# A change to a kernel

A Trainium2 kernel in Tile for eight cores. Each change is traced through the code before it is run; then its result is given, and at the end why.

## The inputs

From the reference program:

~~~python
kernel_name = 'mk_xattn_ffn_d2_seqx_r4_84fd2f'
~~~

The reference program's inputs, by name, type and shape, before any split over the cores:

~~~text
x: bfloat16 [8, 256, 256]
ctx_1024: bfloat16 [8, 256, 256]
L0_xattn_ifgate_w: bfloat16 [16, 768]
L0_xattn_ifgate_b: bfloat16 [16]
L0_xattn_outnorm_w: bfloat16 [256]
L0_ffn_w1: bfloat16 [1024, 256]
L0_ffn_b1: bfloat16 [1024]
L0_ffn_w2: bfloat16 [256, 1024]
L0_ffn_b2: bfloat16 [256]
L1_ffn_Wg: bfloat16 [256, 8]
L1_ffn_bg: bfloat16 [8]
L1_ffn_W1: bfloat16 [8, 256, 1024]
L1_ffn_b1: bfloat16 [8, 1024]
L1_ffn_W2: bfloat16 [8, 1024, 256]
L1_ffn_b2: bfloat16 [8, 256]
~~~

## The kernel

This version passes the check below. Parts that the changes do not touch are left out, as marked.

~~~python
import numpy as np
from contextlib import ExitStack
from concourse import bass, mybir
from concourse.masks import make_identity
F32 = mybir.dt.float32
BF = mybir.dt.bfloat16
H16 = mybir.dt.float16
ACT = mybir.ActivationFunctionType
OP = mybir.AluOpType
AX = mybir.AxisListType
MESH = ("core_a", "core_b", "hbm")
NEG = -30000.0
MAGIC = 1536.0
LOGF = float(np.log(np.float32(1.0 - 10 * 1e-8)))
SC = float(1.0 / np.sqrt(32.0))
LNEXP = "natural_log_exp_and_others"
def input_shard_spec():
    return {"x": (MESH, None, None), "ctx_1024": (MESH, None, None)}
def kernel(tc, ins, outs):
    nc = tc.nc
    V, S, T, G, Y = nc.vector, nc.scalar, nc.tensor, nc.gpsimd, nc.sync
    out = outs[0]
    with ExitStack() as es:
        cst = es.enter_context(tc.tile_pool(name="cst", bufs=1))
        wrk = es.enter_context(tc.tile_pool(name="wrk", bufs=1))
        rot = es.enter_context(tc.tile_pool(name="rot", bufs=2))
        psm = es.enter_context(tc.tile_pool(name="psm", bufs=6, space=bass.MemoryType.PSUM))
        psp = es.enter_context(tc.tile_pool(name="psp", bufs=2, space=bass.MemoryType.PSUM))
        def bank(dt=F32, pool=None):
            n = 512 if dt == F32 else 1024
            return (pool or psm).tile([128, n], dt, tag="b", name="bk")
        def pbank(dt=F32):
            return bank(dt, psp)
        def after(inst):
            return tc.issue_after(getattr(inst, "ins", inst))
        acl = S.preload_act_table_set(LNEXP)
        x_in = cst.tile([128, 2, 256], BF, name="x_in")
        cx = cst.tile([128, 2, 258], BF, name="cx")
        ifw = cst.tile([128, 768], BF, name="ifw")
        V.memset(ifw[:].bitcast(F32), 0.0)
        ifb = cst.tile([1, 16], BF, name="ifb")
        w1n = cst.tile([128, 8, 256], BF, name="w1n")
        rows = cst.tile([1, 2, 256], BF, name="rows")
        w2n = cst.tile([128, 2, 1024], BF, name="w2n")
        b1r = cst.tile([128, 1024], BF, name="b1r")
        wg = cst.tile([128, 2, 8], BF, name="wg")
        bg = cst.tile([1, 8], BF, name="bg")
        mb1 = cst.tile([128, 8, 8], BF, name="mb1")
        mb2 = cst.tile([128, 256], BF, name="mb2")
        W1 = cst.tile([128, 8, 2, 1024], BF, name="W1")
        W2 = cst.tile([128, 8, 8, 256], BF, name="W2")
# ... lines 52 to 64 left out
        ms.enter_context(tc.manual_schedule(engines={mybir.EngineType.PE, mybir.EngineType.Activation, mybir.EngineType.DVE, mybir.EngineType.Pool}))
        onesf = cst.tile([128, 128], F32, name="onesf")
        V.memset(onesf[:], 1.0)
        onesb = cst.tile([1, 128], BF, name="onesb")
        V.memset(onesb[:], 1.0)
        idf = cst.tile([128, 128], F32, name="idf")
        G.affine_select(out=idf[:], in_=onesf[:], pattern=[[-1, 128]], base=0, channel_multiplier=1,
                        compare_op=OP.is_equal, fill=0.0)
        idb = cst.tile([128, 128], BF, name="idb")
        V.tensor_copy(idb[:], idf[:])
        utri = cst.tile([128, 128], H16, name="utri")
        G.affine_select(out=utri[:], in_=onesf[:], pattern=[[1, 128]], base=0, channel_multiplier=-1,
                        compare_op=OP.is_ge, fill=0.0)
        def cbias(v, name):
            t = cst.tile([128, 1], F32, name=name)
            V.memset(t[:], v)
            return t
        e5 = cbias(1e-5, "e5")
        e10 = cbias(1e-10, "e10")
        one1 = cbias(1.0, "one1")
        mg15 = cbias(-15.0, "mg15")
        KS = float(np.sqrt(32e-6))
        ebd = cbias(5e-5 / SC * KS, "ebd")
        ebm = cbias(float(-np.log(SC)), "ebm")
        idh = cst.tile([128, 128], H16, name="idh")
        V.tensor_copy(idh[:], idf[:])
        onesh = cst.tile([128, 128], H16, name="onesh")
        V.tensor_copy(onesh[:], onesf[:])
        onesB = cst.tile([128, 128], BF, name="onesB")
        V.tensor_copy(onesB[:], onesf[:])
        nid = cst.tile([128, 128], H16, name="nid")
        V.tensor_scalar(out=nid[:], in0=idf[:], scalar1=-1.0, scalar2=None, op0=OP.mult)
        sel = cst.tile([128, 8], H16, name="sel")
        V.tensor_tensor(out=sel[:], in0=idh[:, 0:8], in1=idh[:, 64:72], op=OP.add)
        gspT = wrk.tile([128, 256], H16, name="gspT")
        G.memset(gspT[:].bitcast(F32), 0.0)
        Gt = wrk.tile([128, 256], H16, name="Gt")
        G.memset(Gt[:].bitcast(F32), 0.0)
        kZ = cst.tile([128, 8, 256], BF, name="kZ")
        G.memset(kZ[:].rearrange("p a b -> p (a b)").bitcast(F32), 0.0)
        mk = cst.tile([128, 256], H16, name="mk")
        G.memset(mk[:].bitcast(F32), 0.0)
        G.affine_select(out=mk[:], in_=mk[:], pattern=[[1, 256]], base=0, channel_multiplier=-1,
                        compare_op=OP.is_ge, fill=NEG)
        nbig = cst.tile([8, 256], F32, name="nbig")
        G.memset(nbig[:], -3e38)
        va = cst.tile([128, 2, 8, 33], BF, name="va")
        G.memset(va[:, :, :, 32:33], 1.0)
        G.tensor_copy(va[:, :, :, 0:32], cx[:, :, 0:256].rearrange("p n (h d) -> p n h d", h=8))
        iar = wrk.tile([128, 256], BF, name="iar")
# ... lines 115 to 118 left out
        gwb = wrk.tile([128, 2, 128], BF, name="gwb")
        G.memset(gwb[:].rearrange("p a b -> p (a b)").bitcast(F32), 0.0)
        dti = cst.tile([128, 256], F32, name="dti")
# ... lines 122 to 131 left out
        def small(nm, n=1, dt=F32):
            return wrk.tile([128, n], dt, name=nm)
        fq = []
        def fill(n=1):
            for _ in range(n):
                if fq:
                    fq.pop(0)()
        class N:
            pass
        def ternary(wn, nm_, dstv):
            fl = wn[:].rearrange("p a b -> p (a b)")
            o = N()
            o.be = cst.tile([128, 1], F32, name=nm_ + "be")
            o.ib = cst.tile([128, 1], F32, name=nm_ + "ib")
            def p1():
                o.ter = rot.tile([128, 2, 2048], BF, tag="ter", name="ter", bufs=1)
                ab_ = o.ter[:, 0]
                U16 = mybir.dt.uint16
                V.tensor_scalar(out=ab_.bitcast(U16), in0=fl.bitcast(U16), scalar1=0x7FFF, scalar2=None, op0=OP.bitwise_and)
                pt = pbank()
                for q in range(4):
                    T.matmul(pt[:], lhsT=onesB[:], rhs=ab_[:, q * 512:(q + 1) * 512], start=(q == 0), stop=(q == 3))
                jk = rot.tile([128, 512], BF, tag="jk", name="jk", bufs=1)
                S.activation(out=jk[:], in_=pt[:], func=ACT.Copy, accum_out=o.be[:])
            def p2():
                V.tensor_scalar(out=o.be[:], in0=o.be[:], scalar1=1.0 / 262144.0, scalar2=1e-5, op0=OP.mult, op1=OP.max)
                V.reciprocal(o.ib[:], o.be[:])
            def p3():
                V.tensor_scalar(out=o.ter[:, 0], in0=fl, scalar1=o.ib[:], scalar2=192.0, op0=OP.mult, op1=OP.add)
            def p4():
                V.tensor_scalar(out=o.ter[:, 1], in0=o.ter[:, 0], scalar1=193.0, scalar2=191.0, op0=OP.min, op1=OP.max)
            fq.extend([p1, p2, p3, p4])
            for q in range(4):
                def p5(q=q):
                    pt = pbank(BF)
                    for j in range(4):
                        T.transpose(pt[:, j * 128:(j + 1) * 128], o.ter[:, 1, dstv[0](q, j)], idb[:])
                    d = dstv[1](q)
                    if q % 2:
                        S.activation(out=d, in_=pt[:, 0:512], func=ACT.Copy, bias=-192.0)
                    else:
                        V.tensor_scalar(out=d, in0=pt[:, 0:512], scalar1=-192.0, scalar2=None, op0=OP.add)
                fq.append(p5)
            return o
        w1T = cst.tile([128, 2, 1024], BF, name="w1T")
        w2T = cst.tile([128, 8, 256], BF, name="w2T")
        gain = cst.tile([128, 256], F32, name="gain")
        b2b = cst.tile([128, 256], F32, name="b2b")
        def frows():
            pb = pbank()
            T.matmul(pb[:, :], lhsT=onesb[:], rhs=rows[:].rearrange("o a b -> o (a b)"), start=True, stop=True)
            S.activation(out=gain[:], in_=pb[:, 0:256], func=ACT.Identity, bias=one1[:])
            S.copy(b2b[:], pb[:, 256:512])
        def i1(q, j):
            k, f = q // 2, (q % 2) * 4 + j
            return slice(f * 256 + k * 128, f * 256 + k * 128 + 128)
        def i2(q, j):
            ft, dh = q * 2 + j // 2, j % 2
            return slice(dh * 1024 + ft * 128, dh * 1024 + ft * 128 + 128)
        t1 = ternary(w1n, "w1", (i1, lambda q: w1T[:, q // 2, (q % 2) * 512:(q % 2) * 512 + 512]))
        fq.append(frows)
        kf = cst.tile([128, 2, 256], BF, name="kf")
        dec = cst.tile([128, 256], F32, name="dec")
        cT = cst.tile([128, 2, 256], BF, name="cT")
        cTf = cT[:].rearrange("p a b -> p (a b)")
        pk = cst.tile([128, 512], F32, name="pk")
        def k1():
            V.tensor_scalar(out=pk[:], in0=cTf, scalar1=0.0, scalar2=None, op0=OP.max)
            S.activation(out=dec[:], in_=dti[:], func=ACT.Exp, scale=LOGF)
            S.activation(out=pk[:], in_=pk[:], func=ACT.Ln, bias=one1[:], scale=1.0)
            G.affine_select(out=dec[:], in_=dec[:], pattern=[[1, 256]], base=0, channel_multiplier=-1,
                            compare_op=OP.is_ge, fill=0.0)
        def k2():
            V.scalar_tensor_tensor(out=pk[:], in0=cTf, scalar=0.0, in1=pk[:], op0=OP.min, op1=OP.add)
            S.activation(out=kf[:].rearrange("p a b -> p (a b)"), in_=pk[:], func=ACT.Exp, scale=5.0)
        fq.extend([k1, k2])
        t2 = ternary(w2n, "w2", (i2, lambda q: w2T[:, q * 2:(q + 1) * 2, :].rearrange("p a b -> p (a b)")))
        mvA = wrk.tile([128, 2, 2], F32, name="mvA")
        stA = wrk.tile([128, 2, 6], F32, name="stA")
        xn = wrk.tile([128, 2, 256], BF, name="xnA")
# ... lines 212 to 215 left out
        rsA = small("rsA", 2)
        S.activation(out=rsA[:], in_=mvA[:, :, 1], func=ACT.Ln, bias=e5[:], scale=1.0)
        S.activation(out=rsA[:], in_=rsA[:], func=ACT.Exp, scale=-0.5)
        pw = pbank(BF)
        for k in range(6):
            T.transpose(pw[:, k * 128:(k + 1) * 128], ifw[:, k * 128:(k + 1) * 128], idb[:])
        ifT = cst.tile([128, 6, 16], BF, name="ifT")
        S.copy(ifT[:], pw[:, 0:768].rearrange("p (k g) -> p k g", k=6)[:, :, 0:16])
# ... lines 224 to 227 left out
        for t in range(2):
            V.tensor_scalar(out=xn[:, t, :], in0=x_in[:, t, :], scalar1=mvA[:, t, 0:1], scalar2=rsA[:, t:t + 1], op0=OP.subtract, op1=OP.mult)
        S.copy(cTf, pc[:, 0:512])
        pq = bank(BF)
        for t in range(2):
            for c in range(2):
                T.transpose(pq[:, c * 256 + t * 128:c * 256 + t * 128 + 128], xn[:, t, c * 128:(c + 1) * 128], idb[:])
        qT = wrk.tile([128, 2, 256], BF, name="qT")
        V.tensor_copy(qT[:].rearrange("p a b -> p (a b)"), pq[:, 0:512])
        pg = pbank()
        for t in range(2):
            sl = slice(t * 128, (t + 1) * 128)
            o = pg[:, t * 16:t * 16 + 16]
            T.matmul(o, lhsT=onesb[:], rhs=ifb[:], start=True, stop=False)
# ... lines 242 to 245 left out
        r = wrk.tile([128, 2, 16], F32, name="r")
        S.activation(out=r[:].rearrange("p a b -> p (a b)"), in_=pg[:, 0:32], func=ACT.Exp, scale=2.0 / 15.0)
        V.tensor_scalar(out=r[:], in0=r[:], scalar1=1.0, scalar2=None, op0=OP.add)
        V.reciprocal(r[:], r[:])
        ef = wrk.tile([128, 2, 8], F32, name="ef")
        S.activation(out=ef[:], in_=r[:, :, 8:16], func=ACT.Exp, scale=30.0, bias=mg15[:])
        L = wrk.tile([128, 2, 8], F32, name="L")
        S.activation(out=L[:], in_=ef[:], func=ACT.Ln, bias=one1[:], scale=1.0)
        ig = wrk.tile([128, 2, 8], F32, name="ig")
        V.tensor_scalar(out=ig[:], in0=r[:, :, 0:8], scalar1=-30.0, scalar2=15.0, op0=OP.mult, op1=OP.add)
        def kz(p, eng):
            src = pc[p * 32:p * 32 + 32, 0:512].rearrange("q (c s) -> q c s", c=2)
            dst = kZ[p * 32:p * 32 + 32].rearrange("q (c h) s -> q c h s", c=2)[:, :, p, :]
            (S.copy if eng is S else V.tensor_copy)(dst, src)
        kz(0, V)
        kz(1, S)
        Lh = wrk.tile([128, 2, 2, 8], H16, name="Lh")
        V.tensor_copy(Lh[:, 0], L[:])
        V.tensor_tensor(out=Lh[:, 1], in0=L[:], in1=Lh[:, 0], op=OP.subtract)
        kz(2, V)
        kz(3, S)
        pcs = pbank()
        for i in range(2):
            T.matmul(pcs[:, 0:8], lhsT=utri[:], rhs=Lh[:, i, 0, :], start=(i == 0), stop=(i == 1))
        for i in range(2):
            T.matmul(pcs[:, 8:16], lhsT=onesh[:], rhs=Lh[:, i, 0, :], start=(i == 0), stop=False)
        for i in range(2):
            T.matmul(pcs[:, 8:16], lhsT=utri[:], rhs=Lh[:, i, 1, :], start=False, stop=(i == 1))
        gs = wrk.tile([128, 2, 8], F32, name="gs")
        V.tensor_tensor(out=gs[:].rearrange("p a b -> p (a b)"), in0=ig[:].rearrange("p a b -> p (a b)"), in1=pcs[:, 0:16], op=OP.add)
        pgt = pbank()
        for t in range(2):
            T.transpose(pgt[0:8, t * 128:(t + 1) * 128], gs[:, t, :], idf[:])
        V.tensor_tensor_scan(out=Gt[0:8, :], data0=pgt[0:8, 0:256], data1=nbig[:], initial=-3e38, op0=OP.max, op1=OP.max)
        S.copy(gspT[0:8, :], pgt[0:8, 0:256])
        V.tensor_tensor(out=gspT[64:72, :], in0=pgt[0:8, 0:256], in1=gspT[0:8, :], op=OP.subtract)
        csb = wrk.tile([128, 2, 8], F32, name="csb")
        S.copy(csb[:].rearrange("p a b -> p (a b)"), pcs[:, 0:16])
        groups = [([0, 1], 0), ([2, 3], 0), ([4, 5], 0), ([6, 7], 0), ([0, 1, 2, 3], 1), ([4, 5, 6, 7], 1)]
        scs = []
        for gi, (heads, s) in enumerate(groups):
# ... lines 287 to 291 left out
            sc = wrk.tile([128, 512], BF, name=f"sc{gi}")
            if gi % 2 == 0:
                S.copy(sc[:], psc[:])
            else:
                V.tensor_copy(sc[:], psc[:])
            scs.append(sc)
        args = []
        for gi, (heads, s) in enumerate(groups):
            pa = bank()
            w = 256 if s == 0 else 128
            nh = len(heads)
            av = pa[:].rearrange("p (h w) -> p h w", w=w)
            T.matmul(av, lhsT=idh[:], rhs=mk[:, 0:w].unsqueeze(1).to_broadcast([128, nh, w]), start=True, stop=False)
            T.matmul(av, lhsT=gspT[:, s * 128:(s + 1) * 128],
                     rhs=sel[:, heads[0]:heads[-1] + 1].unsqueeze(2).to_broadcast([128, nh, w]), start=False, stop=False)
            args.append(av)
        sTs = []
        for gi, (heads, s) in enumerate(groups):
            w = 256 if s == 0 else 128
            for i, h in enumerate(heads):
                T.matmul(args[gi][:, i, :], lhsT=nid[:, h:h + 1].to_broadcast([128, 128]), rhs=Gt[:, 256 - w:256], start=False, stop=(i == len(heads) - 1))
            D = rot.tile([128, 512], BF, tag="D", name="D", bufs=3)
            S.activation(out=D[:], in_=args[gi].rearrange("p h w -> p (h w)"), func=ACT.Exp)
            sT = wrk.tile([128, len(heads), w], BF, name=f"sT{gi}")
            V.tensor_tensor(out=sT[:].rearrange("p a b -> p (a b)"), in0=scs[gi][:], in1=D[:], op=OP.mult)
            sTs.append(sT)
        pgn = pbank(H16)
        for t in range(2):
            T.transpose(pgn[:, t * 128:(t + 1) * 128], Gt[:, t * 128:(t + 1) * 128], idh[:])
        nm = wrk.tile([128, 2, 8], F32, name="nm")
        V.tensor_tensor(out=nm[:], in0=csb[:], in1=pgn[:, 0:256].rearrange("p (a b) -> p a b", a=2)[:, :, 0:8], op=OP.subtract)
        em = wrk.tile([128, 2, 8], F32, name="em")
        S.activation(out=em[:], in_=nm[:], func=ACT.Exp, bias=ebm[:], scale=1.0)
        fill(9)
        x1 = wrk.tile([128, 2, 256], F32, name="x1")
# ... lines 327 to 335 left out
        sq = wrk.tile([128, 2, 8, 32], F32, name="sqA")
        og = wrk.tile([128, 2, 8, 32], F32, name="ogA")
        d = wrk.tile([128, 2, 8], F32, name="dA")
        ss = wrk.tile([128, 2, 8], F32, name="ssA")
        for t in range(2):
            pv = pvs[t]
            S.activation(out=sq[:, t], in_=pv[:, :, 0:32], func=ACT.Square)
            V.scalar_tensor_tensor(out=d[:, t], in0=pv[:, :, 32], scalar=-1.0, in1=em[:, t, :], op0=OP.mult, op1=OP.max)
            V.tensor_tensor(out=d[:, t], in0=d[:, t], in1=pv[:, :, 32], op=OP.max)
        S.activation(out=d[:], in_=d[:], func=ACT.Square, scale=KS, bias=ebd[:])
        for t in range(2):
            V.tensor_reduce(out=ss[:, t], in_=sq[:, t], axis=AX.X, op=OP.add)
        V.tensor_tensor(out=ss[:], in0=ss[:], in1=d[:], op=OP.add)
        S.activation(out=ss[:], in_=ss[:], func=ACT.Ln, scale=1.0 / 32.0)
        S.activation(out=ss[:], in_=ss[:], func=ACT.Exp, scale=-0.5)
        for t in range(2):
            V.tensor_tensor(out=og[:, t], in0=pvs[t][:, :, 0:32], in1=gain[:].rearrange("p (h d) -> p h d", d=32), op=OP.mult)
        for t in range(2):
            V.tensor_tensor(out=og[:, t], in0=og[:, t], in1=ss[:, t].unsqueeze(2).to_broadcast([128, 8, 32]), op=OP.mult)
            V.tensor_tensor(out=x1[:, t, :], in0=og[:, t].rearrange("p h d -> p (h d)"), in1=x_in[:, t, :], op=OP.add)
        def stats2(x, nm):
            st = wrk.tile([128, 2, 6], F32, name=nm + "st")
            mv = wrk.tile([128, 2, 2], F32, name=nm + "mv")
            for t in range(2):
                V.bn_stats(out=st[:, t, :], in_=x[:, t, :])
            for t in range(2):
                V.bn_aggr(out=mv[:, t, :], in_=st[:, t, :])
            return mv
        x1b = wrk.tile([128, 2, 256], F32, name="x1b")
        xc = wrk.tile([128, 2, 256], F32, name="xc")
        MB, cB, kB, ab, iab, icB, lnB = (wrk.tile([128, 2], F32, name=n) for n in ("MB", "cB", "kB", "abB", "iab", "icB", "lnB"))
        q1 = wrk.tile([128, 2, 256], H16, name="q1")
        q1T = wrk.tile([128, 2, 2, 128], BF, name="q1T")
# ... lines 369 to 371 left out
        S.activation(out=lnB[:], in_=mv[:, :, 1], func=ACT.Ln, scale=1.0 + 1e-5, bias=e10[:])
        S.activation(out=icB[:], in_=lnB[:], func=ACT.Exp, scale=0.5)
        S.activation(out=cB[:], in_=lnB[:], func=ACT.Exp, scale=-0.5)
        gpre = S.preload_act_table_set("gelu_and_others") if False else None
        for t in range(2):
            V.tensor_scalar(out=xc[:, t, :], in0=x1[:, t, :], scalar1=mv[:, t, 0:1], scalar2=None, op0=OP.subtract)
        for t in range(2):
            V.tensor_reduce(out=MB[:, t:t + 1], in_=xc[:, t, :], axis=AX.X, op=OP.max, apply_absolute_value=True)
        V.tensor_scalar(out=MB[:], in0=MB[:], scalar1=1e-10, scalar2=1.0 / 127.0, op0=OP.max, op1=OP.mult)
# ... lines 381 to 383 left out
        V.scalar_tensor_tensor(out=iab[:], in0=kB[:], scalar=t1.ib[:], in1=icB[:], op0=OP.mult, op1=OP.mult)
        V.scalar_tensor_tensor(out=ab[:], in0=MB[:], scalar=t1.be[:], in1=cB[:], op0=OP.mult, op1=OP.mult)
        p1 = bank(H16)
# ... lines 387 to 395 left out
        V.tensor_tensor(out=iar[64:65, :], in0=pr[0:1, 0:256], in1=iar[0:1, :], op=OP.subtract)
        hh = wrk.tile([128, 2, 1024], F32, name="hh")
        am = wrk.tile([128, 2, 2], F32, name="am")
        sqa = wrk.tile([128, 2, 2], F32, name="sqa")
        phs = []
        for t in range(2):
            for n in range(2):
                ph = bank()
                for k in range(2):
                    T.matmul(ph[:], lhsT=q1T[:, t, k, :], rhs=w1T[:, k, n * 512:(n + 1) * 512], start=(k == 0), stop=False)
                phs.append(ph)
        for t in range(2):
            for n in range(2):
                T.matmul(phs[t * 2 + n][:], lhsT=iar[:, t * 128:(t + 1) * 128], rhs=b1r[:, n * 512:(n + 1) * 512], start=False, stop=True)
        for t in range(2):
            for n in range(2):
                hv = hh[:, t, n * 512:(n + 1) * 512]
                S.activation(out=hv, in_=phs[t * 2 + n][:], func=ACT.Gelu, scale=ab[:, t:t + 1])
                V.tensor_reduce(out=am[:, t, n:n + 1], in_=hv, axis=AX.X, op=OP.max, apply_absolute_value=True)
        M2, s2, c2, k2_, ab2 = (wrk.tile([128, 2], F32, name=n) for n in ("M2", "s2", "c2", "k2", "ab2"))
        q2 = wrk.tile([128, 2, 1024], H16, name="q2")
        x2 = wrk.tile([128, 2, 256], F32, name="x2")
        q2T = wrk.tile([128, 2, 8, 128], BF, name="q2T")
        fill(100)
        jkb = wrk.tile([128, 1024], BF, name="jkb")
        for t in range(2):
            S.activation(out=jkb[:], in_=hh[:, t, :], func=ACT.Square, accum_out=s2[:, t:t + 1])
        S.preload_act_table_set(LNEXP)
        S.activation(out=c2[:], in_=s2[:], func=ACT.Ln, scale=1.0 / 1024.0, bias=e5[:])
        S.activation(out=c2[:], in_=c2[:], func=ACT.Exp, scale=-0.5)
        V.tensor_tensor(out=M2[:], in0=am[:, :, 0], in1=am[:, :, 1], op=OP.max)
        V.tensor_scalar(out=M2[:], in0=M2[:], scalar1=float(1e-5 * np.sqrt(1e-5)), scalar2=1.0 / 127.0, op0=OP.max, op1=OP.mult)
        V.reciprocal(k2_[:], M2[:])
        p2s = []
        for t in range(2):
            V.tensor_scalar(out=q2[:, t], in0=hh[:, t], scalar1=k2_[:, t:t + 1], scalar2=MAGIC, op0=OP.mult, op1=OP.add)
            p2 = bank(H16)
            for j in range(8):
                T.transpose(p2[:, j * 128:(j + 1) * 128], q2[:, t, j * 128:(j + 1) * 128], idh[:])
            p2s.append(p2)
        for t in range(2):
            S.activation(out=q2T[:, t, 4:8].rearrange("p a b -> p (a b)"), in_=p2s[t][:, 512:1024], func=ACT.Copy, bias=-MAGIC)
            V.tensor_scalar(out=q2T[:, t, 0:4].rearrange("p a b -> p (a b)"), in0=p2s[t][:, 0:512], scalar1=-MAGIC, scalar2=None, op0=OP.add)
        V.scalar_tensor_tensor(out=ab2[:], in0=M2[:], scalar=t2.be[:], in1=c2[:], op0=OP.mult, op1=OP.mult)
        pys = []
        for t in range(2):
# ... lines 442 to 445 left out
        for t in range(2):
            V.scalar_tensor_tensor(out=x2[:, t, :], in0=pys[t][:, 0:256], scalar=ab2[:, t:t + 1], in1=x1b[:, t, :],
                                   op0=OP.mult, op1=OP.add)
        qf = wrk.tile([128, 2, 2, 128], BF, name="qf")
        rs_ = small("rsC", 2)
        x3 = wrk.tile([128, 2, 256], F32, name="x3")
        mv = stats2(x2, "C")
        S.activation(out=rs_[:], in_=mv[:, :, 1], func=ACT.Ln, bias=e5[:], scale=1.0)
        S.activation(out=rs_[:], in_=rs_[:], func=ACT.Exp, scale=-0.5)
        pp = wrk.tile([128, 2, 256], F32, name="pp")
        mm = wrk.tile([128, 2, 256], F32, name="mm")
        qn = wrk.tile([128, 2, 256], BF, name="qn")
# ... lines 458 to 465 left out
        for t in range(2):
# ... lines 467 to 469 left out
            if t == 0:
                V.tensor_copy(qf[:, t].rearrange("p a b -> p (a b)"), pqc[:, 0:256])
            else:
                S.copy(qf[:, t].rearrange("p a b -> p (a b)"), pqc[:, 0:256])
        p0s, C0s, pos = [], [], []
        for t in range(2):
# ... lines 476 to 479 left out
            C0 = wrk.tile([128, 256], BF, name=f"C0{t}")
# ... lines 481 to 486 left out
        for t in range(2):
            po = bank()
            for s in range(t + 1):
                T.matmul(po[:, 0:257], lhsT=C0s[t][:, s * 128:(s + 1) * 128], rhs=cx[:, s, 0:257], start=(s == 0), stop=(s == t))
            pos.append(po)
        rc = small("rc", 2)
        for t in range(2):
# ... lines 494 to 497 left out
        xT = wrk.tile([128, 2, 256], BF, name="xT")
        xTl = wrk.tile([128, 2, 256], BF, name="xTl")
        rsD = small("rsD", 2)
        xh = wrk.tile([128, 2, 256], BF, name="xh")
        xl = wrk.tile([128, 2, 256], BF, name="xl")
        xf = wrk.tile([128, 2, 256], F32, name="xf")
        mv = stats2(x3, "D")
        S.activation(out=rsD[:], in_=mv[:, :, 1], func=ACT.Ln, bias=e5[:], scale=1.0)
        S.activation(out=rsD[:], in_=rsD[:], func=ACT.Exp, scale=-0.5)
        for t in range(2):
            V.tensor_scalar(out=xh[:, t, :], in0=x3[:, t, :], scalar1=mv[:, t, 0:1], scalar2=rsD[:, t:t + 1], op0=OP.subtract, op1=OP.mult)
        for t in range(2):
            pqd = bank(BF)
# ... lines 511 to 513 left out
        mb1f = cst.tile([128, 8, 8], F32, name="mb1f")
        V.tensor_copy(mb1f[:], mb1[:])
        ob = wrk.tile([128, 2, 256], BF, name="ob")
        acc = wrk.tile([128, 2, 256], F32, name="acc")
        gw = wrk.tile([128, 2, 8], F32, name="gw")
        lg = wrk.tile([128, 2, 8], F32, name="lg")
        m8 = wrk.tile([128, 2, 8], F32, name="m8")
        df, th, wl = small("df", 2), small("thg", 2), small("wl", 2)
        ga = wrk.tile([128, 2, 8], F32, name="ga")
        gwT = wrk.tile([128, 256], BF, name="gwT")
        def gate1():
            for t in range(2):
                V.tensor_scalar(out=xf[:, t], in0=x3[:, t, :], scalar1=mv[:, t, 0:1], scalar2=rsD[:, t:t + 1], op0=OP.subtract, op1=OP.mult)
                V.tensor_tensor(out=xl[:, t, :], in0=xf[:, t], in1=xh[:, t, :], op=OP.subtract)
            pql = pbank(BF)
            for t in range(2):
                for k in range(2):
                    T.transpose(pql[:, k * 256 + t * 128:k * 256 + t * 128 + 128], xl[:, t, k * 128:(k + 1) * 128], idb[:])
            V.tensor_copy(xTl[:].rearrange("p a b -> p (a b)"), pql[:, 0:512])
        def gate2():
            pl = pbank()
            for t in range(2):
# ... lines 536 to 544 left out
            V.tensor_tensor(out=df[:], in0=m8[:, :, 0], in1=m8[:, :, 1], op=OP.subtract)
        def gate3():
            S.activation(out=th[:], in_=df[:], func=ACT.Tanh, scale=0.5)
            V.tensor_scalar(out=wl[:], in0=th[:], scalar1=-0.5, scalar2=0.5, op0=OP.mult, op1=OP.add)
            for t in range(2):
                V.tensor_scalar(out=ga[:, t, :], in0=lg[:, t, :], scalar1=m8[:, t, 0:1], scalar2=th[:, t:t + 1], op0=OP.is_ge, op1=OP.mult)
                V.tensor_scalar(out=gw[:, t, :], in0=lg[:, t, :], scalar1=m8[:, t, 1:2], scalar2=wl[:, t:t + 1], op0=OP.is_ge, op1=OP.mult)
            V.tensor_tensor(out=gw[:], in0=gw[:], in1=ga[:], op=OP.add)
            V.tensor_copy(gwb[:, :, 0:8], gw[:])
            pgw = pbank(BF)
            for t in range(2):
                T.transpose(pgw[:, t * 128:(t + 1) * 128], gwb[:, t, :], idb[:])
            V.tensor_copy(gwT[:], pgw[:, 0:256])
        def gate4():
            pbb = pbank()
            for t in range(2):
                T.matmul(pbb[:, t * 256:(t + 1) * 256], lhsT=gwT[:, t * 128:(t + 1) * 128], rhs=mb2[:], start=True, stop=True)
            V.tensor_tensor(out=acc[:].rearrange("p a b -> p (a b)"), in0=pbb[:], in1=x3[:].rearrange("p a b -> p (a b)"), op=OP.add)
        hTs = {}
        def up(e):
            hT = rot.tile([128, 8, 256], BF, tag="hT", name="hT", bufs=2)
            hTs[e] = hT
            wv = W1[:, e].rearrange("p n (q j) -> p n j q", j=8)
            for j2 in range(4):
# ... lines 569 to 573 left out
                for jj in range(2):
                    j = j2 * 2 + jj
                    S.activation(out=hT[:, j, :], in_=ph[:, jj * 256:(jj + 1) * 256], func=ACT.Gelu, bias=mb1f[:, e, j:j + 1], scale=1.0)
        def down(e):
            hT = hTs[e]
            py = pbank()
            for t in range(2):
                for j in range(8):
                    T.matmul(py[:, t * 256:(t + 1) * 256], lhsT=hT[:, j, t * 128:(t + 1) * 128], rhs=W2[:, e, j, :], start=(j == 0), stop=(j == 7))
            for t in range(2):
                dst = ob if e == 7 else acc
                V.scalar_tensor_tensor(out=dst[:, t, :], in0=py[:, t * 256:(t + 1) * 256], scalar=gw[:, t, e:e + 1], in1=acc[:, t, :],
                                       op0=OP.mult, op1=OP.add)
# ... lines 587 to 598 left out
        every = rot.tile([128, 8, 512], BF, tag="ter", name="every", bufs=1)
        obf = ob[:].rearrange("p a b -> p (a b)")
        with tc.collective(replica_groups=[list(range(8))], shared_outs=[every[:]], sems=1) as cc:
            (recv,) = cc.sems
            cc.remote_dma_broadcast_einops(every[:], obf, remote_sem=recv, repeat="R p f -> S p R f")
            cc.wait_inc(recv, 16, acquire=[every[:]])
# ... lines 605 to 608 left out
~~~

## The check

Each version is built for the chip and then run in the instruction-level simulator with its race detector on. The run must end, and the outputs must be finite and agree with the reference within bounds. A version can fail by a data race, a semaphore race, a deadlock, NaN or inf, wrong values, a read of memory that it has not written, or a refusal by the build. The simulator fills memory that was never written with NaN and refuses most reads of bytes that still belong to an earlier tile. Tile gives a tile its slot at its first write; tiles of one tag take their slots in the order in which the code first writes them, while other ready work may be reordered; a deadlock over slots is found when the kernel is built.

## Change 1, to the kernel above

~~~diff
--- before.py
+++ after.py
@@ -24,8 +24,13 @@
         cst = es.enter_context(tc.tile_pool(name="cst", bufs=1))
         wrk = es.enter_context(tc.tile_pool(name="wrk", bufs=1))
         rot = es.enter_context(tc.tile_pool(name="rot", bufs=2))
-        psm = es.enter_context(tc.tile_pool(name="psm", bufs=6, space=bass.MemoryType.PSUM))
+        psm = es.enter_context(tc.tile_pool(name="psm", bufs=5, space=bass.MemoryType.PSUM))
         psp = es.enter_context(tc.tile_pool(name="psp", bufs=2, space=bass.MemoryType.PSUM))
+        psw = es.enter_context(tc.tile_pool(name="psw", bufs=1, space=bass.MemoryType.PSUM))
+        pwarm = psw.tile([128, 512], F32, name="pwarm")
+        def warm(n):
+            for _ in range(n):
+                T.matmul(pwarm[:], lhsT=onesB[:], rhs=onesB[:, 0:1].to_broadcast([128, 512]), start=True, stop=True)
         def bank(dt=F32, pool=None):
             n = 512 if dt == F32 else 1024
             return (pool or psm).tile([128, n], dt, tag="b", name="bk")
@@ -131,47 +136,45 @@
             Y.dma_start(out=W2[:, e], in_=ins["L1_ffn_W2"][e].rearrange("(p j) d -> p j d", j=8))
         def small(nm, n=1, dt=F32):
             return wrk.tile([128, n], dt, name=nm)
-        fq = []
-        def fill(n=1):
-            for _ in range(n):
-                if fq:
-                    fq.pop(0)()
         class N:
             pass
-        def ternary(wn, nm_, dstv):
+        ter = cst.tile([128, 2, 2048], BF, name="ter")
+        def ternary(wn, nm_, slot, idx, dsts):
             fl = wn[:].rearrange("p a b -> p (a b)")
             o = N()
+            o.ter = ter[:, slot]
             o.be = cst.tile([128, 1], F32, name=nm_ + "be")
             o.ib = cst.tile([128, 1], F32, name=nm_ + "ib")
-            def p1():
-                o.ter = rot.tile([128, 2, 2048], BF, tag="ter", name="ter", bufs=1)
-                ab_ = o.ter[:, 0]
+            cs = cst.tile([128, 1], F32, name=nm_ + "cs")
+            def absv():
                 U16 = mybir.dt.uint16
-                V.tensor_scalar(out=ab_.bitcast(U16), in0=fl.bitcast(U16), scalar1=0x7FFF, scalar2=None, op0=OP.bitwise_and)
-                pt = pbank()
-                for q in range(4):
-                    T.matmul(pt[:], lhsT=onesB[:], rhs=ab_[:, q * 512:(q + 1) * 512], start=(q == 0), stop=(q == 3))
-                jk = rot.tile([128, 512], BF, tag="jk", name="jk", bufs=1)
-                S.activation(out=jk[:], in_=pt[:], func=ACT.Copy, accum_out=o.be[:])
-            def p2():
-                V.tensor_scalar(out=o.be[:], in0=o.be[:], scalar1=1.0 / 262144.0, scalar2=1e-5, op0=OP.mult, op1=OP.max)
+                V.tensor_scalar(out=o.ter.bitcast(U16), in0=fl.bitcast(U16), scalar1=0x7FFF, scalar2=None, op0=OP.bitwise_and)
+            def colsum():
+                o.pt = pbank()
+                for q in range(16):
+                    T.matmul(o.pt[:, 0:1], lhsT=o.ter[:, q * 128:(q + 1) * 128], rhs=onesB[:, 0:1], start=(q == 0), stop=(q == 15))
+            def total(eng):
+                (S.copy if eng is S else V.tensor_copy)(cs[:], o.pt[:, 0:1])
+                T.matmul(o.pt[:, 1:2], lhsT=onesf[:], rhs=cs[:], start=True, stop=True)
+            def beta():
+                V.tensor_scalar(out=o.be[:], in0=o.pt[:, 1:2], scalar1=1.0 / 262144.0, scalar2=1e-5, op0=OP.mult, op1=OP.max)
                 V.reciprocal(o.ib[:], o.be[:])
-            def p3():
-                V.tensor_scalar(out=o.ter[:, 0], in0=fl, scalar1=o.ib[:], scalar2=192.0, op0=OP.mult, op1=OP.add)
-            def p4():
-                V.tensor_scalar(out=o.ter[:, 1], in0=o.ter[:, 0], scalar1=193.0, scalar2=191.0, op0=OP.min, op1=OP.max)
-            fq.extend([p1, p2, p3, p4])
-            for q in range(4):
-                def p5(q=q):
-                    pt = pbank(BF)
-                    for j in range(4):
-                        T.transpose(pt[:, j * 128:(j + 1) * 128], o.ter[:, 1, dstv[0](q, j)], idb[:])
-                    d = dstv[1](q)
-                    if q % 2:
-                        S.activation(out=d, in_=pt[:, 0:512], func=ACT.Copy, bias=-192.0)
-                    else:
-                        V.tensor_scalar(out=d, in0=pt[:, 0:512], scalar1=-192.0, scalar2=None, op0=OP.add)
-                fq.append(p5)
+            def rnd():
+                V.tensor_scalar(out=o.ter, in0=fl, scalar1=o.ib[:], scalar2=192.0, op0=OP.mult, op1=OP.add)
+            def clip(eng):
+                eng.tensor_scalar(out=o.ter, in0=o.ter, scalar1=193.0, scalar2=191.0, op0=OP.min, op1=OP.max)
+            def tr(q):
+                pt = pbank(BF)
+                for j in range(8):
+                    T.transpose(pt[:, j * 128:(j + 1) * 128], o.ter[:, idx(q, j)], idb[:])
+                return pt
+            def ev(q, h, pt, eng):
+                d, src = dsts(q * 2 + h), pt[:, h * 512:(h + 1) * 512]
+                if eng is S:
+                    S.activation(out=d, in_=src, func=ACT.Copy, bias=-192.0)
+                else:
+                    V.tensor_scalar(out=d, in0=src, scalar1=-192.0, scalar2=None, op0=OP.add)
+            o.absv, o.colsum, o.total, o.beta, o.rnd, o.clip, o.tr, o.ev = absv, colsum, total, beta, rnd, clip, tr, ev
             return o
         w1T = cst.tile([128, 2, 1024], BF, name="w1T")
         w2T = cst.tile([128, 8, 256], BF, name="w2T")
@@ -182,30 +185,18 @@
             T.matmul(pb[:, :], lhsT=onesb[:], rhs=rows[:].rearrange("o a b -> o (a b)"), start=True, stop=True)
             S.activation(out=gain[:], in_=pb[:, 0:256], func=ACT.Identity, bias=one1[:])
             S.copy(b2b[:], pb[:, 256:512])
-        def i1(q, j):
-            k, f = q // 2, (q % 2) * 4 + j
+        def i1(k, f):
             return slice(f * 256 + k * 128, f * 256 + k * 128 + 128)
         def i2(q, j):
-            ft, dh = q * 2 + j // 2, j % 2
+            ft, dh = q * 4 + j // 2, j % 2
             return slice(dh * 1024 + ft * 128, dh * 1024 + ft * 128 + 128)
-        t1 = ternary(w1n, "w1", (i1, lambda q: w1T[:, q // 2, (q % 2) * 512:(q % 2) * 512 + 512]))
-        fq.append(frows)
+        t1 = ternary(w1n, "w1", 0, i1, lambda q: w1T[:, q // 2, (q % 2) * 512:(q % 2) * 512 + 512])
+        t2 = ternary(w2n, "w2", 1, i2, lambda q: w2T[:, q * 2:(q + 1) * 2, :].rearrange("p a b -> p (a b)"))
         kf = cst.tile([128, 2, 256], BF, name="kf")
         dec = cst.tile([128, 256], F32, name="dec")
         cT = cst.tile([128, 2, 256], BF, name="cT")
         cTf = cT[:].rearrange("p a b -> p (a b)")
         pk = cst.tile([128, 512], F32, name="pk")
-        def k1():
-            V.tensor_scalar(out=pk[:], in0=cTf, scalar1=0.0, scalar2=None, op0=OP.max)
-            S.activation(out=dec[:], in_=dti[:], func=ACT.Exp, scale=LOGF)
-            S.activation(out=pk[:], in_=pk[:], func=ACT.Ln, bias=one1[:], scale=1.0)
-            G.affine_select(out=dec[:], in_=dec[:], pattern=[[1, 256]], base=0, channel_multiplier=-1,
-                            compare_op=OP.is_ge, fill=0.0)
-        def k2():
-            V.scalar_tensor_tensor(out=pk[:], in0=cTf, scalar=0.0, in1=pk[:], op0=OP.min, op1=OP.add)
-            S.activation(out=kf[:].rearrange("p a b -> p (a b)"), in_=pk[:], func=ACT.Exp, scale=5.0)
-        fq.extend([k1, k2])
-        t2 = ternary(w2n, "w2", (i2, lambda q: w2T[:, q * 2:(q + 1) * 2, :].rearrange("p a b -> p (a b)")))
         mvA = wrk.tile([128, 2, 2], F32, name="mvA")
         stA = wrk.tile([128, 2, 6], F32, name="stA")
         xn = wrk.tile([128, 2, 256], BF, name="xnA")
@@ -216,6 +207,7 @@
         rsA = small("rsA", 2)
         S.activation(out=rsA[:], in_=mvA[:, :, 1], func=ACT.Ln, bias=e5[:], scale=1.0)
         S.activation(out=rsA[:], in_=rsA[:], func=ACT.Exp, scale=-0.5)
+        warm(3)
         pw = pbank(BF)
         for k in range(6):
             T.transpose(pw[:, k * 128:(k + 1) * 128], ifw[:, k * 128:(k + 1) * 128], idb[:])
@@ -228,12 +220,18 @@
         for t in range(2):
             V.tensor_scalar(out=xn[:, t, :], in0=x_in[:, t, :], scalar1=mvA[:, t, 0:1], scalar2=rsA[:, t:t + 1], op0=OP.subtract, op1=OP.mult)
         S.copy(cTf, pc[:, 0:512])
+        S.activation(out=dec[:], in_=dti[:], func=ACT.Exp, scale=LOGF)
+        G.affine_select(out=dec[:], in_=dec[:], pattern=[[1, 256]], base=0, channel_multiplier=-1,
+                        compare_op=OP.is_ge, fill=0.0)
+        warm(1)
         pq = bank(BF)
         for t in range(2):
             for c in range(2):
                 T.transpose(pq[:, c * 256 + t * 128:c * 256 + t * 128 + 128], xn[:, t, c * 128:(c + 1) * 128], idb[:])
         qT = wrk.tile([128, 2, 256], BF, name="qT")
         V.tensor_copy(qT[:].rearrange("p a b -> p (a b)"), pq[:, 0:512])
+        V.tensor_scalar(out=pk[:], in0=cTf, scalar1=0.0, scalar2=None, op0=OP.max)
+        t1.absv()
         pg = pbank()
         for t in range(2):
             sl = slice(t * 128, (t + 1) * 128)
@@ -245,6 +243,9 @@
                 T.matmul(o, lhsT=qT[:, c, sl], rhs=ifT[:, c, :], start=False, stop=(c == 1))
         r = wrk.tile([128, 2, 16], F32, name="r")
         S.activation(out=r[:].rearrange("p a b -> p (a b)"), in_=pg[:, 0:32], func=ACT.Exp, scale=2.0 / 15.0)
+        t1.colsum()
+        warm(4)
+        S.activation(out=pk[:], in_=pk[:], func=ACT.Ln, bias=one1[:], scale=1.0)
         V.tensor_scalar(out=r[:], in0=r[:], scalar1=1.0, scalar2=None, op0=OP.add)
         V.reciprocal(r[:], r[:])
         ef = wrk.tile([128, 2, 8], F32, name="ef")
@@ -257,6 +258,7 @@
             src = pc[p * 32:p * 32 + 32, 0:512].rearrange("q (c s) -> q c s", c=2)
             dst = kZ[p * 32:p * 32 + 32].rearrange("q (c h) s -> q c h s", c=2)[:, :, p, :]
             (S.copy if eng is S else V.tensor_copy)(dst, src)
+        t1.total(S)
         kz(0, V)
         kz(1, S)
         Lh = wrk.tile([128, 2, 2, 8], H16, name="Lh")
@@ -264,7 +266,7 @@
         V.tensor_tensor(out=Lh[:, 1], in0=L[:], in1=Lh[:, 0], op=OP.subtract)
         kz(2, V)
         kz(3, S)
-        pcs = pbank()
+        pcs = bank()
         for i in range(2):
             T.matmul(pcs[:, 0:8], lhsT=utri[:], rhs=Lh[:, i, 0, :], start=(i == 0), stop=(i == 1))
         for i in range(2):
@@ -273,12 +275,16 @@
             T.matmul(pcs[:, 8:16], lhsT=utri[:], rhs=Lh[:, i, 1, :], start=False, stop=(i == 1))
         gs = wrk.tile([128, 2, 8], F32, name="gs")
         V.tensor_tensor(out=gs[:].rearrange("p a b -> p (a b)"), in0=ig[:].rearrange("p a b -> p (a b)"), in1=pcs[:, 0:16], op=OP.add)
-        pgt = pbank()
+        pgt = bank()
         for t in range(2):
             T.transpose(pgt[0:8, t * 128:(t + 1) * 128], gs[:, t, :], idf[:])
+        V.scalar_tensor_tensor(out=pk[:], in0=cTf, scalar=0.0, in1=pk[:], op0=OP.min, op1=OP.add)
+        S.activation(out=kf[:].rearrange("p a b -> p (a b)"), in_=pk[:], func=ACT.Exp, scale=5.0)
+        warm(2)
         V.tensor_tensor_scan(out=Gt[0:8, :], data0=pgt[0:8, 0:256], data1=nbig[:], initial=-3e38, op0=OP.max, op1=OP.max)
         S.copy(gspT[0:8, :], pgt[0:8, 0:256])
         V.tensor_tensor(out=gspT[64:72, :], in0=pgt[0:8, 0:256], in1=gspT[0:8, :], op=OP.subtract)
+        t1.beta()
         csb = wrk.tile([128, 2, 8], F32, name="csb")
         S.copy(csb[:].rearrange("p a b -> p (a b)"), pcs[:, 0:16])
         groups = [([0, 1], 0), ([2, 3], 0), ([4, 5], 0), ([6, 7], 0), ([0, 1, 2, 3], 1), ([4, 5, 6, 7], 1)]
@@ -295,7 +301,11 @@
             else:
                 V.tensor_copy(sc[:], psc[:])
             scs.append(sc)
-        args = []
+        t1.rnd()
+        t1.clip(V)
+        t2.absv()
+        frows()
+        sTs = []
         for gi, (heads, s) in enumerate(groups):
             pa = bank()
             w = 256 if s == 0 else 128
@@ -304,17 +314,16 @@
             T.matmul(av, lhsT=idh[:], rhs=mk[:, 0:w].unsqueeze(1).to_broadcast([128, nh, w]), start=True, stop=False)
             T.matmul(av, lhsT=gspT[:, s * 128:(s + 1) * 128],
                      rhs=sel[:, heads[0]:heads[-1] + 1].unsqueeze(2).to_broadcast([128, nh, w]), start=False, stop=False)
-            args.append(av)
-        sTs = []
-        for gi, (heads, s) in enumerate(groups):
-            w = 256 if s == 0 else 128
             for i, h in enumerate(heads):
-                T.matmul(args[gi][:, i, :], lhsT=nid[:, h:h + 1].to_broadcast([128, 128]), rhs=Gt[:, 256 - w:256], start=False, stop=(i == len(heads) - 1))
+                T.matmul(av[:, i, :], lhsT=nid[:, h:h + 1].to_broadcast([128, 128]), rhs=Gt[:, 256 - w:256], start=False, stop=(i == len(heads) - 1))
             D = rot.tile([128, 512], BF, tag="D", name="D", bufs=3)
-            S.activation(out=D[:], in_=args[gi].rearrange("p h w -> p (h w)"), func=ACT.Exp)
+            S.activation(out=D[:], in_=pa[:], func=ACT.Exp)
             sT = wrk.tile([128, len(heads), w], BF, name=f"sT{gi}")
             V.tensor_tensor(out=sT[:].rearrange("p a b -> p (a b)"), in0=scs[gi][:], in1=D[:], op=OP.mult)
             sTs.append(sT)
+        t2.colsum()
+        t2.total(S)
+        t2.beta()
         pgn = pbank(H16)
         for t in range(2):
             T.transpose(pgn[:, t * 128:(t + 1) * 128], Gt[:, t * 128:(t + 1) * 128], idh[:])
@@ -322,7 +331,9 @@
         V.tensor_tensor(out=nm[:], in0=csb[:], in1=pgn[:, 0:256].rearrange("p (a b) -> p a b", a=2)[:, :, 0:8], op=OP.subtract)
         em = wrk.tile([128, 2, 8], F32, name="em")
         S.activation(out=em[:], in_=nm[:], func=ACT.Exp, bias=ebm[:], scale=1.0)
-        fill(9)
+        t2.rnd()
+        t2.clip(G)
+        wt = [t1.tr(0), t1.tr(1)]
         x1 = wrk.tile([128, 2, 256], F32, name="x1")
         pvs = []
         for t in range(2):
@@ -342,12 +353,20 @@
             S.activation(out=sq[:, t], in_=pv[:, :, 0:32], func=ACT.Square)
             V.scalar_tensor_tensor(out=d[:, t], in0=pv[:, :, 32], scalar=-1.0, in1=em[:, t, :], op0=OP.mult, op1=OP.max)
             V.tensor_tensor(out=d[:, t], in0=d[:, t], in1=pv[:, :, 32], op=OP.max)
+        t1.ev(0, 0, wt[0], S)
+        t1.ev(0, 1, wt[0], S)
         S.activation(out=d[:], in_=d[:], func=ACT.Square, scale=KS, bias=ebd[:])
+        t1.ev(1, 0, wt[1], S)
         for t in range(2):
             V.tensor_reduce(out=ss[:, t], in_=sq[:, t], axis=AX.X, op=OP.add)
         V.tensor_tensor(out=ss[:], in0=ss[:], in1=d[:], op=OP.add)
         S.activation(out=ss[:], in_=ss[:], func=ACT.Ln, scale=1.0 / 32.0)
         S.activation(out=ss[:], in_=ss[:], func=ACT.Exp, scale=-0.5)
+        t1.ev(1, 1, wt[1], S)
+        wt = [t2.tr(0), t2.tr(1)]
+        warm(4)
+        t2.ev(0, 0, wt[0], S)
+        t2.ev(0, 1, wt[0], S)
         for t in range(2):
             V.tensor_tensor(out=og[:, t], in0=pvs[t][:, :, 0:32], in1=gain[:].rearrange("p (h d) -> p h d", d=32), op=OP.mult)
         for t in range(2):
@@ -372,7 +391,10 @@
         S.activation(out=lnB[:], in_=mv[:, :, 1], func=ACT.Ln, scale=1.0 + 1e-5, bias=e10[:])
         S.activation(out=icB[:], in_=lnB[:], func=ACT.Exp, scale=0.5)
         S.activation(out=cB[:], in_=lnB[:], func=ACT.Exp, scale=-0.5)
-        gpre = S.preload_act_table_set("gelu_and_others") if False else None
+        t2.ev(1, 0, wt[1], S)
+        t2.ev(1, 1, wt[1], S)
+        S.preload_act_table_set("gelu_and_others")
+        warm(4)
         for t in range(2):
             V.tensor_scalar(out=xc[:, t, :], in0=x1[:, t, :], scalar1=mv[:, t, 0:1], scalar2=None, op0=OP.subtract)
         for t in range(2):
@@ -404,38 +426,58 @@
                 for k in range(2):
                     T.matmul(ph[:], lhsT=q1T[:, t, k, :], rhs=w1T[:, k, n * 512:(n + 1) * 512], start=(k == 0), stop=False)
                 phs.append(ph)
-        for t in range(2):
             for n in range(2):
                 T.matmul(phs[t * 2 + n][:], lhsT=iar[:, t * 128:(t + 1) * 128], rhs=b1r[:, n * 512:(n + 1) * 512], start=False, stop=True)
-        for t in range(2):
-            for n in range(2):
-                hv = hh[:, t, n * 512:(n + 1) * 512]
-                S.activation(out=hv, in_=phs[t * 2 + n][:], func=ACT.Gelu, scale=ab[:, t:t + 1])
-                V.tensor_reduce(out=am[:, t, n:n + 1], in_=hv, axis=AX.X, op=OP.max, apply_absolute_value=True)
+        warm(6)
         M2, s2, c2, k2_, ab2 = (wrk.tile([128, 2], F32, name=n) for n in ("M2", "s2", "c2", "k2", "ab2"))
         q2 = wrk.tile([128, 2, 1024], H16, name="q2")
         x2 = wrk.tile([128, 2, 256], F32, name="x2")
         q2T = wrk.tile([128, 2, 8, 128], BF, name="q2T")
-        fill(100)
         jkb = wrk.tile([128, 1024], BF, name="jkb")
+        C2 = float(1e-5 * np.sqrt(1e-5))
+        def amax(t, n):
+            V.tensor_reduce(out=am[:, t, n:n + 1], in_=hh[:, t, n * 512:(n + 1) * 512], axis=AX.X, op=OP.max, apply_absolute_value=True)
+        def mx(t, i):
+            c1 = slice(t, t + 1)
+            if i == 0:
+                V.tensor_tensor(out=M2[:, c1], in0=am[:, t, 0:1], in1=am[:, t, 1:2], op=OP.max)
+            elif i == 1:
+                V.tensor_scalar(out=M2[:, c1], in0=M2[:, c1], scalar1=C2, scalar2=1.0 / 127.0, op0=OP.max, op1=OP.mult)
+            else:
+                V.reciprocal(k2_[:, c1], M2[:, c1])
+        def quant(t):
+            V.tensor_scalar(out=q2[:, t], in0=hh[:, t], scalar1=k2_[:, t:t + 1], scalar2=MAGIC, op0=OP.mult, op1=OP.add)
+            p2 = bank(H16)
+            for j in range(8):
+                T.transpose(p2[:, j * 128:(j + 1) * 128], q2[:, t, j * 128:(j + 1) * 128], idh[:])
+            return p2
+        def qev(t, h, p2):
+            V.tensor_scalar(out=q2T[:, t, h * 4:h * 4 + 4].rearrange("p a b -> p (a b)"), in0=p2[:, h * 512:(h + 1) * 512], scalar1=-MAGIC, scalar2=None, op0=OP.add)
+        for t in range(2):
+            for n in range(2):
+                S.activation(out=hh[:, t, n * 512:(n + 1) * 512], in_=phs[t * 2 + n][:], func=ACT.Gelu, scale=ab[:, t:t + 1])
         for t in range(2):
             S.activation(out=jkb[:], in_=hh[:, t, :], func=ACT.Square, accum_out=s2[:, t:t + 1])
         S.preload_act_table_set(LNEXP)
         S.activation(out=c2[:], in_=s2[:], func=ACT.Ln, scale=1.0 / 1024.0, bias=e5[:])
         S.activation(out=c2[:], in_=c2[:], func=ACT.Exp, scale=-0.5)
-        V.tensor_tensor(out=M2[:], in0=am[:, :, 0], in1=am[:, :, 1], op=OP.max)
-        V.tensor_scalar(out=M2[:], in0=M2[:], scalar1=float(1e-5 * np.sqrt(1e-5)), scalar2=1.0 / 127.0, op0=OP.max, op1=OP.mult)
-        V.reciprocal(k2_[:], M2[:])
-        p2s = []
-        for t in range(2):
-            V.tensor_scalar(out=q2[:, t], in0=hh[:, t], scalar1=k2_[:, t:t + 1], scalar2=MAGIC, op0=OP.mult, op1=OP.add)
-            p2 = bank(H16)
-            for j in range(8):
-                T.transpose(p2[:, j * 128:(j + 1) * 128], q2[:, t, j * 128:(j + 1) * 128], idh[:])
-            p2s.append(p2)
-        for t in range(2):
-            S.activation(out=q2T[:, t, 4:8].rearrange("p a b -> p (a b)"), in_=p2s[t][:, 512:1024], func=ACT.Copy, bias=-MAGIC)
-            V.tensor_scalar(out=q2T[:, t, 0:4].rearrange("p a b -> p (a b)"), in0=p2s[t][:, 0:512], scalar1=-MAGIC, scalar2=None, op0=OP.add)
+        amax(0, 0)
+        amax(0, 1)
+        mx(0, 0)
+        amax(1, 0)
+        mx(0, 1)
+        mx(0, 2)
+        amax(1, 1)
+        p2a = quant(0)
+        mx(1, 0)
+        mx(1, 1)
+        mx(1, 2)
+        warm(2)
+        p2b = quant(1)
+        qev(0, 0, p2a)
+        qev(0, 1, p2a)
+        qev(1, 0, p2b)
+        qev(1, 1, p2b)
         V.scalar_tensor_tensor(out=ab2[:], in0=M2[:], scalar=t2.be[:], in1=c2[:], op0=OP.mult, op1=OP.mult)
         pys = []
         for t in range(2):
@@ -446,6 +488,7 @@
         for t in range(2):
             V.scalar_tensor_tensor(out=x2[:, t, :], in0=pys[t][:, 0:256], scalar=ab2[:, t:t + 1], in1=x1b[:, t, :],
                                    op0=OP.mult, op1=OP.add)
+        warm(4)
         qf = wrk.tile([128, 2, 2, 128], BF, name="qf")
         rs_ = small("rsC", 2)
         x3 = wrk.tile([128, 2, 256], F32, name="x3")
@@ -471,6 +514,7 @@
                 V.tensor_copy(qf[:, t].rearrange("p a b -> p (a b)"), pqc[:, 0:256])
             else:
                 S.copy(qf[:, t].rearrange("p a b -> p (a b)"), pqc[:, 0:256])
+        warm(2)
         p0s, C0s, pos = [], [], []
         for t in range(2):
             p0 = bank()
@@ -489,6 +533,7 @@
             for s in range(t + 1):
                 T.matmul(po[:, 0:257], lhsT=C0s[t][:, s * 128:(s + 1) * 128], rhs=cx[:, s, 0:257], start=(s == 0), stop=(s == t))
             pos.append(po)
+        warm(9)
         rc = small("rc", 2)
         for t in range(2):
             V.tensor_scalar(out=rc[:, t:t + 1], in0=pos[t][:, 256:257], scalar1=1e-8, scalar2=None, op0=OP.add)
@@ -504,6 +549,7 @@
         mv = stats2(x3, "D")
         S.activation(out=rsD[:], in_=mv[:, :, 1], func=ACT.Ln, bias=e5[:], scale=1.0)
         S.activation(out=rsD[:], in_=rsD[:], func=ACT.Exp, scale=-0.5)
+        S.preload_act_table_set("gelu_and_others")
         for t in range(2):
             V.tensor_scalar(out=xh[:, t, :], in0=x3[:, t, :], scalar1=mv[:, t, 0:1], scalar2=rsD[:, t:t + 1], op0=OP.subtract, op1=OP.mult)
         for t in range(2):
@@ -596,12 +642,12 @@
             down(e - 1)
         down(7)
         ms.close()
-        every = rot.tile([128, 8, 512], BF, tag="ter", name="every", bufs=1)
+        every = ter[:].rearrange("p a (b c) -> p (a b) c", c=512)
         obf = ob[:].rearrange("p a b -> p (a b)")
-        with tc.collective(replica_groups=[list(range(8))], shared_outs=[every[:]], sems=1) as cc:
+        with tc.collective(replica_groups=[list(range(8))], shared_outs=[every], sems=1) as cc:
             (recv,) = cc.sems
-            cc.remote_dma_broadcast_einops(every[:], obf, remote_sem=recv, repeat="R p f -> S p R f")
-            cc.wait_inc(recv, 16, acquire=[every[:]])
+            cc.remote_dma_broadcast_einops(every, obf, remote_sem=recv, repeat="R p f -> S p R f")
+            cc.wait_inc(recv, 16, acquire=[every])
         ov = out.rearrange("r (n p) d -> p r n d", p=128)
         for r_ in range(8):
             Y.dma_start(out=ov[:, r_], in_=every[:, r_].rearrange("p (n d) -> p n d", n=2))
~~~

### Trace

1. Hunks in order.
 - Pools: `psm` goes from 6 to 5 banks; new `psw`, 1 bank, holds `pwarm`; `warm(n)` issues matmuls into it.
 - `ternary`: `fq`/`fill` go; `ter` [128,2,2048] BF moves to `cst`, with one half per weight; new `cs`; the work is split into absv, colsum, total, beta, rnd, clip, tr, ev.
 - `i1`, `i2` are re-indexed; `k1`, `k2` go inline.
 - Stage A: `warm`, `dec`, `pk`, `t1.*` are interleaved; `pcs`, `pgt` move to `bank()`.
 - Groups: two loops merge into one; `frows`, `t2.*` are called directly.
 - Evacuations of w1T and w2T go to ScalarE; a gelu preload is added.
 - FFN: the `iar` matmuls move into the loop; amax, mx, quant, qev are per t.
 - Later: more `warm`, and a second gelu preload.
 - End: `every` becomes a view of `ter`.

2. PSUM total. 5 + 2 + 1 = 8 banks, and each tile is 512 x 4 or 1024 x 2 = 2048 bytes. The Trainium skill's PSUM page gives 8 banks of 2 KiB, so this fits exactly.

3. Are `warm` operands legal and written? `onesB` is bf16 [128,128], written by `V.tensor_copy(onesB[:], onesf[:])` before the first `warm(3)`; the closure is defined earlier but called later. The moving operand is [128,512] by step 0 and the output is one bank. Nothing reads `pwarm`, and only the PE writes it. No other tile shares its bank, so its `first_mm` clears nobody's bits.

4. `psp` slots, 2. Can a tile be first written while two older ones still have later accesses in program order? `pw` is finished by `S.copy(ifT...)`. `pg` is finished by the Exp into `r`, which stands before `t1.colsum()`. `t1.pt` lives from colsum to `t1.beta()`. `pc` comes from an unseen pool; if from `psp`, it lives to `kz(3, S)`, and then `pc` and `t1.pt` make two, while `pcs`, `pgt` are now in `psm`. So two is the maximum either way.
 Next are `pb` of `frows`, `t2.pt` (finished by `t2.beta()`), `pgn` (finished by `nm`), then `wt[0]`, `wt[1]`. The second pair `t2.tr(0)`, `t2.tr(1)` is written after `t1.ev(1, 1, wt[1], S)`, so both old slots have their last readers ahead. `t2.ev(1, 1...)` stands before `p1` and the printed use of `pr`.

5. `psm` slots, 5. Formerly six `pa` tiles were open together in `args`; would that hang with five? No: the merged loop writes `pa`, reads it by `S.activation(out=D[:], in_=pa[:]...)`, and moves on. Trip 0 needs one slot, trip 5 needs a slot whose reader was trip 0's Exp. `pc` (if here), `pq`, `pcs`, `pgt` make at most four before the first `psc`; `csb` reads `pcs` before the group loop. `phs` takes four, the fifth stays free; `p2a` takes the fifth, and `p2b` takes a bank whose Gelu precedes it in program order. `pys`, `p0s`, `pos` come in pairs. No printed cycle.

6. Merged loop arithmetic. `pa[:]` has 512 columns: groups 0 to 3 fill 2 x 256, groups 4 and 5 fill 4 x 128, so the whole read is written. `start=True` only on the mask matmul; the others accumulate on set bits in that bank.

7. Column sum. Trip q=0 takes `lhsT=o.ter[:, 0:128]`, K=128, M=128, N=1; q=7 takes 896:1024; q=15 takes 1920:2048. Output row m is the sum over partitions and q. `total` copies column 0 to `cs` (fp32, 128 rows), then `onesf` times `cs` gives the grand total on every partition in column 1; both operands are fp32. Does `start=True` there spoil column 0? It clears bits, not data, and column 0 has already been copied: the matmul depends on `cs`. `beta` reads column 1 with 1/262144 = 1/(128 x 2048), the same mean as before. The PE write after the ScalarE read in the bank is ordered by that same dependence.

8. In-place rounding. `rnd` overwrites |w| after the PE read it in `colsum`; `beta` lies on that chain through `o.ib`. Around 192, bf16 has step 1, so the write rounds as before. `clip` reads and writes identical addresses, so the partial-overlap hazard of the two-port mode does not arise. `t2.clip(G)` works on SBUF only, so GpSimd's ban on PSUM is not touched; 191 to 193 are exact in bf16.

9. Transposes. For w1, `i1(k, f)` with k=0, f=0 gives 0:128; k=1, f=7 gives 1920:2048. Half h holds f = 4h..4h+3 and goes to `dsts(q*2+h)` = w1T[:, q, h*512:...], equal to the former map. For w2, q=1, j=7: ft=7, dh=1, slice 1920:2048; the former q'=3, j=3 gives ft=7, dh=1. Equal. All four evacuations per weight are present: (0,0), (0,1), (1,0), (1,1), and w1T is complete before `ph`, w2T before `pys` by position.

10. Removed queue. Did `fill` do anything now lost? `frows()` is called, before `gain` is read for `og`. `k1` and `k2` appear inline: `dec` Exp then affine_select; `pk` max, Ln, min-add, then `kf` Exp. `cTf` is written by `S.copy(cTf, pc[:, 0:512])` before either `pk` use. An unseen `fill` call cannot be ruled on; both printed ones are removed.

11. FFN split. `iar` gets its printed last row before the `phs` loop, so the bias matmuls see it; each of the four banks gets its own `start` and one `stop=True`. `am[:,0,0]` and `am[:,0,1]` are written by amax before `mx(0, 0)`; `amax(1, 0)`, `amax(1, 1)` precede `mx(1, 0)`. `quant(0)` follows `mx(0, 2)`; `quant(1)` follows `mx(1, 2)`. `qev` covers h=0 and 1 for both t, so q2T is complete. `ab2` needs both M2 columns, both done.

12. Tables. The gelu preload precedes Gelu; `S.preload_act_table_set(LNEXP)` follows the Squares and precedes Ln. Could the second gelu preload leave Tanh in `gate3` without its entry? The ScalarE page says the back end puts a load before each activation that needs one, so a wrong set would cost time rather than values.

13. Collective buffer. `every` merges steps 2048 (a) and 512 (b, count 4) into step 512, count 8: [128,8,512] BF, 8192 bytes, all of `ter`. Could a remote write land on live ternary data? The last local readers are `t2.tr(1)` transposes, long before `down(7)` produces `ob`. On the peers' side, `shared_outs=[every]` names the bytes whose earlier accesses gate the exchange, and `acquire=[every]` orders the output DMAs. SBUF swaps 8 KiB in `rot` for 8 KiB in `cst` and loses `jk`, so it shrinks.

14. Weighing. Nothing printed fails. The riskiest new accesses are the remote writes into `ter` itself, closed by `shared_outs=[every]`, and the five-bank `psm`, closed by reading `pa` inside its own trip. Unseen lines (gate2, 224 to 227, 387 to 395) leave some doubt about slots. The forecast is that it passes.

Verdict before the run: it passes the check (chance of passing: 82 in 100).

### Result

The version passed the check.

## Why change 1 passed

A near version deadlocked:

~~~text
concourse.bass_interp.DeadlockException: Deadlock detected!
Tile bk_340 (needed by I-341, InstMatmult from kernel.py::279) is waiting for a slot of tag 'b' of pool 'psp' (bufs=2); all of that tag's slots are held by bk_292, bk_331.
If the tiles on a line above must be live at the same time, raise bufs= for their tag or give some of them another tag.
Core 0, ins I-342, InstMatmult from kernel.py::279 deadlocked waiting for instruction I-341, InstMatmult from kernel.py::279 to start in instruction I-342
Core 0, ins I-345, InstMatmult from kernel.py::33 deadlocked waiting for instruction I-342, InstMatmult from kernel.py::279 to start in instruction I-345
[cut]
~~~

From that version to this one (the hunks that bear on the fault; 5 others are left out):

~~~diff
--- before.py
+++ after.py
@@ -266,5 +267,5 @@
         kz(2, V)
         kz(3, S)
-        pcs = pbank()
+        pcs = bank()
         for i in range(2):
             T.matmul(pcs[:, 0:8], lhsT=utri[:], rhs=Lh[:, i, 0, :], start=(i == 0), stop=(i == 1))
@@ -275,5 +276,5 @@
         gs = wrk.tile([128, 2, 8], F32, name="gs")
         V.tensor_tensor(out=gs[:].rearrange("p a b -> p (a b)"), in0=ig[:].rearrange("p a b -> p (a b)"), in1=pcs[:, 0:16], op=OP.add)
-        pgt = pbank()
+        pgt = bank()
         for t in range(2):
             T.transpose(pgt[0:8, t * 128:(t + 1) * 128], gs[:, t, :], idf[:])
~~~

The place most easily broken is the two-slot `psp` pool between `t1.colsum()` and `t1.beta()`. The bank `o.pt` is first written by `t1.colsum()` and last read by `V.tensor_scalar(out=o.be[:], in0=o.pt[:, 1:2]...` in `t1.beta()`, so it holds one slot across the whole gate section.

In the near version `pcs = pbank()` took the other slot. `pcs` is read by the add into `gs`, and again by `S.copy(csb[:]..., pcs[:, 0:16])`, which the code writes after the scan and after `t1.beta()`. Then `pgt = pbank()` asked for a third slot, and both holders' last readers stand behind readers of `pgt` on their own engines: `t1.beta()` behind the scan on VectorE, and the copy into `csb` behind `S.copy(gspT[0:8, :], pgt[0:8, 0:256])` on ScalarE.

The message fits. `bk_340` of pool `psp` (bufs=2) waits at a matmul, with `bk_292` and `bk_331` holding the slots. By the second hunk's header, line 279 of the near version is the `T.transpose(pgt...)` line, so `bk_340` is `pgt`. Counting one number per tile and per instruction through the code of this version, `bk_292` falls on `o.pt` and `bk_331` on `pcs`. The `warm` matmul I-345 queues behind it.

Here `pcs = bank()` and `pgt = bank()` use `psm`, with five slots, so neither asks for a slot of `psp` while `o.pt` holds one. The rule, from the message and the slot rule in the check, is that tiles that must live together need as many slots of their tag. The original kernel also used `pbank()` for both, but there the ternary bank was not open then: `fill(9)` came later.

The trace in hindsight. The forecast was right. Steps 4 and 5 decided it: `o.pt` lives to `t1.beta()`, and `pcs` and `pgt` sit in `psm`. Step 4 did not say that leaving these two in `psp` would have made three live tiles.

Steps 4 and 5 left the pool of `pc` open and assumed pairs for `pys` and `p0s`, whose allocations are partly left out; step 5's claim rests on them. Step 10 also set aside unseen `fill` calls. The passing build settles the slot doubts in both pools; the simulator pass settles nothing about the chip.

To carry over. When work that holds a PSUM bank over several calls is interleaved into another section, count the banks of that tag live at each new first write, up to each one's last reader in engine order.
